# Cross-attention, selective-scan mixer and mixture-of-experts layer over eight batches

A Trainium2 kernel in raw Bass, and a series of changes to it. Each change is traced through the code, then its result is given.

The layer runs as stages in explicit blocks: `queries`, `attention`, `mixer_in`, `mixer_scan` and `experts`, each with one instruction stream per engine. In `queries` the vector engine normalises eight batches, PE transposes and projects them, and the scalar and pool engines meanwhile split each loaded `whole` entry into a rounded high part and its remainder. In `attention` PE makes scores one head ahead, transposes the probabilities through two `t_ps` slots, and weighs the values from a ring of `pt` slots filled by the scalar and vector engines. Within a block, order between engines and DMAs comes from counting semaphores: each `then_inc` raises a count, and a `wait_ge` elsewhere names the value that must have been reached.

## The inputs

The reference program's inputs, by name, type and shape:

~~~text
x: float32 [8, 128, 512]
ctx_1024: float32 [8, 2048, 512]
L0_xattn_Wq: float32 [512, 512]
L0_xattn_bq: float32 [512]
L0_xattn_Wk: float32 [512, 512]
L0_xattn_bk: float32 [512]
L0_xattn_Wv: float32 [512, 512]
L0_xattn_bv: float32 [512]
L0_xattn_Wo: float32 [512, 512]
L0_xattn_bo: float32 [512]
L0_attn_w_in: float32 [512, 2048]
L0_attn_b_in: float32 [2048]
L0_attn_w_conv: float32 [4, 1024]
L0_attn_b_conv: float32 [1024]
L0_attn_w_x: float32 [1024, 96]
L0_attn_w_dt: float32 [64, 1024]
L0_attn_A_log: float32 [1024, 16]
L0_attn_D: float32 [1024]
L0_attn_w_out: float32 [1024, 512]
L0_ffn_dw_kernel: float32 [512, 1, 3]
L0_ffn_dw_bias: float32 [512]
L0_ffn_pw_w: float32 [512, 512]
L0_ffn_pw_b: float32 [512]
L0_ffn_router_w: float32 [8, 512]
L0_ffn_router_b: float32 [8]
L0_ffn_expert_w: float32 [8, 512, 512]
L0_ffn_expert_b: float32 [8, 512]
L0_ffn_out_w: float32 [512, 512]
L0_ffn_out_b: float32 [512]
L0_ffn_norm_w: float32 [512]
L0_ffn_ff_down_w: float32 [128, 512]
L0_ffn_ff_down_b: float32 [128]
L0_ffn_ff_up_w: float32 [512, 128]
L0_ffn_ff_up_b: float32 [512]
~~~

## The kernel

This version passes the check below. Parts that the changes do not touch are left out, as marked.

~~~python
from contextlib import ExitStack
import concourse.bass as bass
from concourse import mybir
F32 = mybir.dt.float32
F32R = mybir.dt.float32r
U32 = mybir.dt.uint32
ALU = mybir.AluOpType
ACT = mybir.ActivationFunctionType
AX = mybir.AxisListType
P = 128
BANK = 512
B, L, D = 8, 128, 512
KC = D // P
T = B * L
SKV = 2048
H, DH = 16, 32
HG = P // DH
CH = SKV // BANK
KV = BANK // P
EPS = 1e-5
RING = 4
class Stage:
    def __init__(self, nc, ctx, prefix):
        self.nc, self.ctx, self.prefix = nc, ctx, prefix
    def sb(self, name, shape, dt=F32):
        return self.ctx.enter_context(self.nc.sbuf_tensor(f"{self.prefix}_{name}", shape, dt))
    def ps(self, name, shape):
        return self.ctx.enter_context(self.nc.psum_tensor(f"{self.prefix}_{name}", shape, F32))
    def sems(self, *names):
        return [self.ctx.enter_context(self.nc.semaphore(f"{self.prefix}_{n}")) for n in names]
def layer_norm_steps(eng, x, out, stats, mv, rstd, root_ready, var_ready, chain, done, b, base):
    eng.bn_stats(stats, x).then_inc(chain, 1)
    eng.wait_ge(chain, base + 1)
    eng.bn_aggr(mv, stats).then_inc(chain, 1)
    eng.wait_ge(chain, base + 2)
    eng.tensor_scalar(rstd, mv[:, 1:2], EPS, None, ALU.add).then_inc(var_ready, 1)
    eng.wait_ge(root_ready, b + 1)
    eng.reciprocal(rstd, rstd).then_inc(chain, 1)
    eng.wait_ge(chain, base + 3)
    eng.tensor_scalar(out, x, mv[:, 0:1], rstd, ALU.subtract, ALU.mult).then_inc(done, 1)
def queries(nc, x, wq_t, bq, ident_dram, to_split, q_scratch):
    with ExitStack() as ctx:
        st = Stage(nc, ctx, "q")
        xt = st.sb("x", [P, B, D])
        xn = st.sb("xn", [P, 2, D])
        xn_t = st.sb("xnT", [P, KC, T])
        w = st.sb("wq", [P, KC, D])
        bias = st.sb("bq", [P, KC])
        q_t = st.sb("qT", [P, B, KC, L])
        q_hi, q_lo = st.sb("q_hi", [P, B, KC, L], F32R), st.sb("q_lo", [P, B, KC, L], F32R)
        whole = st.sb("whole", [P, len(to_split), KC, BANK])
        ident = st.sb("ident", [P, P])
        stats = st.sb("stats", [P, B, 6])
        mv = st.sb("mv", [P, B, 2])
        rstd = st.sb("rstd", [P, B])
        tp = st.ps("tp", [P, 2, BANK])
        qp = st.ps("qp", [P, 4, BANK])
        x_in, w_in, chain, var_ready, root_ready, normed, turned, copied, q_made, q_out, hi_out, lo_out, stored = st.sems(
            "x_in", "w_in", "chain", "var_ready", "root_ready", "normed", "turned", "copied", "q_made",
            "q_out", "hi_out", "lo_out", "stored")
        whole_in = st.sems(*[f"whole_in{n}" for n in range(len(to_split))])
        split_hi, split_lo = st.sems("split_hi", "split_lo")
        block = ctx.enter_context(nc.Block())
        tile_of = lambda n: (slice(4 * (n // KC), 4 * (n // KC) + 4), n % KC)
        @block.sync
        def _(sp):
            def load_whole(n):
                sp.dma_start(whole[:, n], to_split[n][0]).then_inc(whole_in[n], 16)
            load_whole(0)
            sp.dma_start(xt[:], x.rearrange("b l d -> l b d")).then_inc(x_in, 16)
            load_whole(1)
            sp.dma_start(ident[:], ident_dram).then_inc(w_in, 16)
            sp.dma_start(w[:], wq_t).then_inc(w_in, 16)
            sp.dma_start(bias[:], bq).then_inc(w_in, 16)
            for n in range(2, len(to_split)):
                load_whole(n)
            for half in range(2):
                for m in range(KC):
                    bs = slice(B // 2 * half, B // 2 * (half + 1))
                    for part, (src, out) in enumerate(((q_hi, hi_out), (q_lo, lo_out))):
                        sp.wait_ge(out, KC * half + m + 1)
                        sp.dma_start(q_scratch[bs, part, m].rearrange("b p l -> p b l"),
                                     src[:, bs, m, :].bitcast(F32)).then_inc(stored, 16)
            sp.wait_ge(stored, 64 * KC)
        @block.scalar
        def _(act):
            def split(n):
                act.wait_ge(whole_in[n], 16)
                nc.scalar.copy(to_split[n][1], whole[:, n]).then_inc(split_hi, 1)
            split(0)
            for b in range(B):
                act.wait_ge(var_ready, b + 1)
                nc.scalar.activation(rstd[:, b:b + 1], rstd[:, b:b + 1], ACT.Sqrt).then_inc(root_ready, 1)
                if b in (1, 3, 5):
                    split((b + 1) // 2)
            for n in range(2 * KC):
                bs, m = tile_of(n)
                act.wait_ge(q_out, n + 1)
                nc.scalar.copy(q_hi[:, bs, m, :], q_t[:, bs, m, :]).then_inc(hi_out, 1)
        @block.gpsimd
        def _(pool):
            for n, (_, hi, lo) in enumerate(to_split):
                pool.wait_ge(split_hi, n + 1)
                nc.gpsimd.tensor_tensor(lo, whole[:, n], hi.bitcast(F32), ALU.subtract).then_inc(split_lo, 1)
        @block.vector
        def _(dve):
            def finish_norm(b):
                dve.wait_ge(turned, b + 1)
                dve.tensor_copy(xn_t[:, :, b * L:(b + 1) * L],
                                tp[:, b % 2, :].rearrange("p (k l) -> p k l", k=KC)).then_inc(copied, 1)
            def empty(n):
                bs, m = tile_of(n)
                dve.wait_ge(q_made, n + 1)
                dve.tensor_scalar(q_t[:, bs, m, :], qp[:, n % 4, :].rearrange("p (b l) -> p b l", l=L),
                                  bias[:, m:m + 1], float(DH) ** -0.5, ALU.add, ALU.mult).then_inc(q_out, 1)
            def rest(n):
                bs, m = tile_of(n)
                dve.wait_ge(hi_out, n + 1)
                dve.tensor_tensor(q_lo[:, bs, m, :], q_t[:, bs, m, :], q_hi[:, bs, m, :].bitcast(F32),
                                  ALU.subtract).then_inc(lo_out, 1)
            dve.wait_ge(x_in, 16)
            for b in range(B):
                if b >= 2:
                    dve.wait_ge(turned, b - 1)
                layer_norm_steps(dve, xt[:, b, :], xn[:, b % 2, :], stats[:, b, :], mv[:, b, :],
                                 rstd[:, b:b + 1], root_ready, var_ready, chain, normed, b, 3 * b)
                if b >= 1:
                    finish_norm(b - 1)
            finish_norm(B - 1)
            for n in range(2 * KC):
                empty(n)
                if n >= 1:
                    rest(n - 1)
            rest(2 * KC - 1)
        @block.tensor
        def _(pe):
            pe.wait_ge(w_in, 48)
            def project(n):
                g, m = n // KC, n % KC
                if n >= 4:
                    pe.wait_ge(q_out, n - 3)
                for k in range(KC):
                    mm = pe.matmul(qp[:, n % 4, :], w[:, k, m * P:(m + 1) * P], xn_t[:, k, g * BANK:(g + 1) * BANK],
                                   start=(k == 0), stop=(k == KC - 1))
                mm.then_inc(q_made, 1)
            for b in range(B):
                pe.wait_ge(normed, b + 1)
                if b >= 2:
                    pe.wait_ge(copied, b - 1)
                for k in range(KC):
                    mm = pe.transpose(tp[:, b % 2, k * L:(k + 1) * L], xn[:, b % 2, k * P:(k + 1) * P], ident[:])
                mm.then_inc(turned, 1)
                if b >= B // 2:
                    if b == B // 2:
                        pe.wait_ge(copied, B // 2)
                    project(b - B // 2)
            pe.wait_ge(copied, B)
            for n in range(KC, 2 * KC):
                project(n)
def attention(nc, ctx_t, wk, wv, c_hi, c_lo, bk, bv, ident_dram, q_scratch, k_scratch, a_scratch):
    S_RING, T_RING, PT_RING = 5, 2, 3
    with ExitStack() as ctx:
        st = Stage(nc, ctx, "a")
        (wk_hi, wk_lo), (wv_hi, wv_lo) = wk, wv
        raw = st.sb("raw", [P, KC, BANK])
        k_hi, k_lo = st.sb("k_hi", [P, 2, KC, BANK], F32R), st.sb("k_lo", [P, 2, KC, BANK], F32R)
        v = st.sb("v", [P, SKV // P, D])
        stack = st.sb("stack", [P, RING, SKV], F32R)
        q_stack = st.sb("q_stack", [P, H, L], F32R)
        probs = st.sb("probs", [P, 2, SKV])
        pt = st.sb("pt", [P, PT_RING, KV, L])
        out_t = st.sb("out_t", [P, KC, L])
        ident = st.sb("ident", [P, P])
        bias_k = st.sb("bias_k", [P, KC])
        bias_v = st.sb("bias_v", [P, D])
        mx = st.sb("mx", [P, 2, CH])
# ... lines 177 to 195 left out
        AHEAD = 2
# ... lines 197 to 201 left out
        PAIR_ACT, PAIR_DVE = 5, 3
        quarter = lambda r: slice(DH * r, DH * r + DH)
        @block.sync
        def _(sp):
            sp.dma_start(ident[:], ident_dram).then_inc(small_in, 16)
            sp.dma_start(bias_k[:], bk).then_inc(small_in, 16)
            sp.dma_start(bias_v[:], bv.partition_broadcast(P)).then_inc(small_in, 16)
# ... lines 209 to 241 left out
            def heads(b):
                for s in range(2):
                    sp.wait_ge(k_stored[s], 64 * b + 64)
                load_queries(b, slice(1, KC), q_rest_in)
                for h in range(RING, H):
                    sp.wait_ge(scored, CH * H * b + CH * (h - RING + 1))
                    load_stack(h)
                sp.wait_ge(out_ready, KC * b + KC)
                sp.dma_start(a_scratch[b], out_t[:]).then_inc(a_stored, 16)
            project(0, first=True)
            with sp.Fori(0, B - 2) as b:
# ... lines 253 to 259 left out
        def _(pool):
            def split(b, c):
                pool.wait_ge(split_hi, CH * b + c + 1)
                nc.gpsimd.tensor_tensor(c_lo[:, c % 2], raw[:], c_hi[:, c % 2].bitcast(F32),
                                        ALU.subtract).then_inc(split_lo, 1)
            with pool.Fori(0, B - 1) as b:
                for c in range(CH):
                    split(b, c)
            for c in range(CH - AHEAD):
                split(B - 1, c)
        @block.scalar
        def _(act):
# ... lines 272 to 278 left out
            def project(b, final, started):
                for c in range(CH):
                    if not (started and c == 0):
                        for m in range(KC):
                            round_k(b, c, m, started)
                    if c < (CH - AHEAD if final else CH - 1):
                        split_ahead(b, c)
# ... lines 286 to 289 left out
            def empty_pt(b, h, i):
                act.wait_ge(turned, CH * H * b + CH * h + i + 1)
                nc.scalar.copy(pt[:, pt_of(h, i)], t_ps[:, t_of(h, i), :].rearrange("p (j l) -> p j l", j=KV))\
                   .then_inc(pt_act, 1)
# ... lines 294 to 299 left out
            def heads(b, more):
                for h in range(H):
                    for i in range(CH - 1):
                        exponentials(b, h, i)
                    if h == H - 1 and more:
                        exponentials(b, h, CH - 1)
                        split_ahead(b, CH - 1)
                        round_k(b + 1, 0, 0)
                        round_k(b + 1, 0, 1)
                        empty_pt(b, h, 0)
                        round_k(b + 1, 0, 2)
                        empty_pt(b, h, 1)
                        round_k(b + 1, 0, 3)
                        empty_pt(b, h, 2)
                    else:
                        empty_pt(b, h, 0)
                        exponentials(b, h, CH - 1)
                        for i in act_copies(h)[1:]:
                            empty_pt(b, h, i)
# ... lines 319 to 326 left out
        def _(dve):
# ... lines 328 to 342 left out
            def project(b, started):
                for c in range(CH):
                    if not (started and c == 0):
                        for m in range(KC):
                            rest_of_k(b, c, m)
                    if started and c == 1:
                        dve.wait_ge(a_stored, 16 * b)
                    for j in range(KV):
                        if c == CH - 1 and j >= 2:
                            maxima(b, 0, 2 * j - 4)
                            maxima(b, 0, 2 * j - 3)
                        dve.wait_ge(projected, 32 * b + 8 * c + KC + j + 1)
                        dve.tensor_tensor(v[:, KV * c + j, :], v_tile(c, j), bias_v[:], ALU.add).then_inc(v_out, 1)
                negate_max(b, 0)
# ... lines 357 to 363 left out
            def empty_pt(b, h, i):
                dve.wait_ge(turned, CH * H * b + CH * h + i + 1)
                dve.tensor_copy(pt[:, pt_of(h, i)], t_ps[:, t_of(h, i), :].rearrange("p (j l) -> p j l", j=KV))\
                   .then_inc(pt_dve, 1)
# ... lines 368 to 402 left out
        def _(pe):
# ... lines 404 to 407 left out
            def project_k(b, c, m, started):
                if m == 0 and (started or c >= AHEAD):
                    pe.wait_ge(split_lo, CH * b + c - AHEAD + 1)
                if c >= 1:
                    pe.wait_ge(v_out, 16 * b + 4 * (c - 1) + m + 1)
                part = slice(m * P, (m + 1) * P)
                for k in range(KC):
                    mm = three(s_ps[:, tile_bank(m), :], wk_hi[:, k, part], wk_lo[:, k, part], c_hi[:, c % 2, k, :],
                               c_lo[:, c % 2, k, :], k == 0, k == KC - 1)
                mm.then_inc(projected, 1)
            def project_v(b, c, j):
                if c < CH - 1:
                    pe.wait_ge(klo_out, 16 * b + 4 * c + j + 1)
                elif j >= T_RING:
                    pe.wait_ge(v_out, 16 * b + 4 * c + j - T_RING + 1)
                part = slice(j * P, (j + 1) * P)
                for k in range(KC):
# ... lines 425 to 427 left out
            def project(b, started):
                for c in range(CH):
                    if not (started and c == 0):
                        for m in range(KC):
                            project_k(b, c, m, started)
                    for j in range(KV):
                        if c == CH - 1 and j == 2:
                            for i in range(CH):
                                scores(b, 0, i)
                        project_v(b, c, j)
                        if started and c == 0 and j < 2:
                            last_values(b - 1, j)
            def scores(b, h, i):
# ... lines 441 to 452 left out
                if item >= S_RING:
                    pe.wait_ge(exped, 64 * b + item - S_RING + 1)
                elif bank in [tile_bank(j) for j in range(KV)]:
                    j = [tile_bank(j) for j in range(KV)].index(bank)
# ... lines 457 to 459 left out
            def pt_ready(b, h, i):
                if i in act_copies(h):
                    pe.wait_ge(pt_act, PAIR_ACT * (H // 2 * b + h // 2) + len(act_copies(0)) * (h % 2) + i + 1)
                else:
                    place = i - 1 if h % 2 == 0 else PAIR_DVE
                    pe.wait_ge(pt_dve, PAIR_DVE * (H // 2 * b + h // 2) + place)
            def turn(b, h, i):
                pe.wait_ge(exped, 64 * b + 4 * h + i + 1)
                n = CH * h + i
                if n < T_RING:
                    pe.wait_ge(v_out, 16 * b + 14 + n + 1)
                else:
                    pt_ready(b, (n - T_RING) // CH, (n - T_RING) % CH)
                for j in range(KV):
                    col = i * BANK + j * P
                    mm = pe.transpose(t_ps[:, t_of(h, i), j * L:(j + 1) * L], probs[:, h % 2, col:col + P], ident[:])
                mm.then_inc(turned, 1)
            def weigh(b, h, i):
                p = h % HG
                pt_ready(b, h, i)
                if i == 0 and h >= HG and p == 0:
                    pe.wait_ge(out_ready, KC * b + h // HG)
                for j in range(KV):
                    mm = pe.matmul(o_ps[DH * p:DH * p + DH, :L], v[:, KV * i + j, DH * h:DH * h + DH],
                                   pt[:, pt_of(h, i), j, :], start=(i == 0 and j == 0),
                                   stop=(i == CH - 1 and j == KV - 1), tile_position=(0, DH * p))
                if i == CH - 1 and p == HG - 1:
                    pe.wait_ge(inv_ready, KC * b + h // HG + 1)
                    pe.transpose(o_ps[:, L:2 * L], inv_wide[:].rearrange("p h d -> p (h d)"), ident[:])\
                      .then_inc(inv_turned, 1)
            def last_values(b, half):
                if half == 0:
                    weigh(b, H - 1, 0)
                    turn(b, H - 1, 3)
                    weigh(b, H - 1, 1)
                else:
                    weigh(b, H - 1, 2)
                    weigh(b, H - 1, 3)
            def heads(b, more):
                for h in range(H):
                    def ahead(i):
                        if h + 1 < H:
                            scores(b, h + 1, i)
                        elif more:
                            pe.wait_ge(exped, 64 * b + CH * H + i - S_RING + 1)
                            project_k(b + 1, 0, i, True)
                    ahead(0)
                    if h >= 1:
                        weigh(b, h - 1, 0)
                        turn(b, h - 1, 3)
                        weigh(b, h - 1, 1)
                    ahead(1)
                    turn(b, h, 0)
                    ahead(2)
                    if h >= 1:
                        weigh(b, h - 1, 2)
                    turn(b, h, 1)
                    ahead(3)
                    if h >= 1:
                        weigh(b, h - 1, 3)
                    turn(b, h, 2)
            project(0, False)
            with pe.Fori(0, B - 1) as b:
                heads(b, True)
                project(b + 1, True)
            heads(B - 1, False)
            for half in range(2):
                last_values(B - 1, half)
DIN = 2 * D
DT = DIN // P
N, DTR, TW = 16, 64, 4
XD = DTR + 2 * N
G, BG = 2, B // 2
def mixer_in(nc, a_scratch, x, wo_t, bo, w_in, b_in, w_conv, b_conv, w_x, ident_dram, xres, u, gate, xd):
    with ExitStack() as ctx:
        st = Stage(nc, ctx, "m")
# ... lines 536 to 538 left out
        QUARTERS = 2 * DIN // BANK
# ... lines 540 to 542 left out
        wc = st.sb("wc", [P, DT, TW])
        bc = st.sb("bc", [P, DT])
        wx = st.sb("wx", [P, DT, XD])
        ident = st.sb("ident", [P, P])
        xn = st.sb("xn", [P, 2, D])
        xn_hi = st.sb("xn_hi", [P, B, KC, L], F32R)
        xn_lo = at[:].bitcast(F32R)
        PADDED = L + TW - 1
        xc = st.sb("xc", [P, 2, B, PADDED])
        acc = st.sb("acc", [P, 2, B, L])
        stats, mv, rstd = st.sb("stats", [P, B, 6]), st.sb("mv", [P, B, 2]), st.sb("rstd", [P, B])
        op = st.ps("op", [P, 2, BANK])
        tp = st.ps("tp", [P, 2, BANK])
        ip = st.ps("ip", [P, 4, BANK])
        (w_in_s, x_in, biased, o_made, added, chain, var_ready, root_ready, normed, turned, copied, i_made,
         i_out, taps, conv_done, u_done, padded, xd_made, xd_out, a_in, xn_rounded, wi_hi_out, wi_lo_out) = st.sems(
            "w_in", "x_in", "biased", "o_made", "added", "chain", "var_ready", "root_ready", "normed", "turned",
            "copied", "i_made", "i_out", "taps", "conv_done", "u_done", "padded", "xd_made", "xd_out",
            "a_in", "xn_rounded", "wi_hi_out", "wi_lo_out")
        wi_in = st.sems("wi_in0", "wi_in1")
        block = ctx.enter_context(nc.Block())
        @block.sync
        def _(sp):
            sp.dma_start(wo[:], wo_t).then_inc(a_in, 16)
            sp.dma_start(at[:], a_scratch.rearrange("b p m l -> p b m l")).then_inc(a_in, 16)
            sp.dma_start(ident[:], ident_dram).then_inc(a_in, 16)
            sp.dma_start(xres[:], x.rearrange("b l d -> l b d")).then_inc(x_in, 16)
            sp.dma_start(bo_all[:], bo.partition_broadcast(P)).then_inc(x_in, 16)
            for q in range(QUARTERS):
                if q == 2:
                    for dst, src in ((bi, b_in), (wc, w_conv), (bc, b_conv), (wx, w_x)):
                        sp.dma_start(dst[:], src).then_inc(w_in_s, 16)
                if q >= 2:
                    sp.wait_ge(wi_lo_out, q - 1)
                sp.dma_start(wi_raw[:, q % 2], w_in[:, :, q * BANK:(q + 1) * BANK]).then_inc(wi_in[q % 2], 16)
        @block.gpsimd
        def _(pool):
            nc.gpsimd.memset(xc[:, :, :, 0:TW - 1], 0.0).then_inc(padded, 1)
            pool.wait_ge(x_in, 32)
            for b in range(B):
                nc.gpsimd.tensor_tensor(xres[:, b, :], xres[:, b, :], bo_all[:], ALU.add).then_inc(biased, 1)
            for q in range(QUARTERS):
                pool.wait_ge(wi_hi_out, q + 1)
                nc.gpsimd.tensor_tensor(wi_lo[:, q % 2], wi_raw[:, q % 2], wi_hi[:, q % 2].bitcast(F32),
                                        ALU.subtract).then_inc(wi_lo_out, 1)
        @block.scalar
        def _(act):
            def round_w(q):
                act.wait_ge(wi_in[q % 2], 16 * (q // 2) + 16)
                if q >= 2:
                    act.wait_ge(i_made, G * KC * (q - 1))
                nc.scalar.copy(wi_hi[:, q % 2], wi_raw[:, q % 2]).then_inc(wi_hi_out, 1)
            def round_x(b):
                act.wait_ge(turned, b + 1)
                nc.scalar.copy(xn_hi[:, b], tp[:, b % 2, :].rearrange("p (k l) -> p k l", k=KC))\
                   .then_inc(xn_rounded, 1)
            for b in range(B):
                act.wait_ge(var_ready, b + 1)
                nc.scalar.activation(rstd[:, b:b + 1], rstd[:, b:b + 1], ACT.Sqrt).then_inc(root_ready, 1)
                if b >= 1:
                    round_x(b - 1)
# ... lines 604 to 606 left out
            act.wait_ge(w_in_s, 64)
            act.wait_ge(padded, 1)
            for c in range(2 * DT):
                if c in (KC, 2 * KC):
                    round_w(c // KC + 1)
                for g in range(G):
                    n = G * c + g
                    act.wait_ge(i_made, n + 1)
                    if c < DT:
                        if c >= 2 and g == 0:
                            act.wait_ge(conv_done, c - 1)
                        nc.scalar.activation(xc[:, c % 2, BG * g:BG * g + BG, TW - 1:],
                                             ip[:, n % 4, :].rearrange("p (b l) -> p b l", l=L), ACT.Identity,
                                             bias=bi[:, c:c + 1]).then_inc(i_out, 1)
                    else:
                        nc.scalar.activation(gate[:, c - DT, g * BANK:(g + 1) * BANK], ip[:, n % 4, :], ACT.Silu,
                                             bias=bi[:, c:c + 1]).then_inc(i_out, 1)
                if 1 <= c <= DT:
                    act.wait_ge(conv_done, c)
                    nc.scalar.activation(u[:, c - 1, :], acc[:, (c - 1) % 2].rearrange("p b l -> p (b l)"), ACT.Silu,
                                         bias=bc[:, c - 1:c]).then_inc(u_done, 1)
        @block.vector
        def _(dve):
            def finish_norm(b):
                dve.wait_ge(xn_rounded, b + 1)
                dve.tensor_tensor(xn_lo[:, b], tp[:, b % 2, :].rearrange("p (k l) -> p k l", k=KC),
                                  xn_hi[:, b].bitcast(F32), ALU.subtract).then_inc(copied, 1)
            for b in range(B):
                dve.wait_ge(o_made, b + 1)
# ... lines 636 to 638 left out
                if b >= 2:
                    dve.wait_ge(turned, b - 1)
                layer_norm_steps(dve, xres[:, b, :], xn[:, b % 2, :], stats[:, b, :], mv[:, b, :],
                                 rstd[:, b:b + 1], root_ready, var_ready, chain, normed, b, 3 * b)
# ... lines 643 to 646 left out
            for c in range(DT):
                dve.wait_ge(i_out, G * c + G)
                if c >= 2:
                    dve.wait_ge(u_done, c - 1)
                s = c % 2
                dve.tensor_scalar(acc[:, s], xc[:, s, :, TW - 1:TW - 1 + L], wc[:, c, TW - 1:TW], None,
                                  ALU.mult).then_inc(taps, 1)
                for k in range(TW - 1):
                    dve.wait_ge(taps, 3 * c + k + 1)
                    dve.scalar_tensor_tensor(out=acc[:, s], in0=xc[:, s, :, k:k + L], scalar=wc[:, c, k:k + 1],
                                             in1=acc[:, s], op0=ALU.mult, op1=ALU.add)\
                       .then_inc(conv_done if k == TW - 2 else taps, 1)
            for g in range(G):
                dve.wait_ge(xd_made, g + 1)
                dve.tensor_copy(xd[0:XD, g * BANK:(g + 1) * BANK], op[0:XD, g, :]).then_inc(xd_out, 1)
        @block.tensor
        def _(pe):
            pe.wait_ge(a_in, 48)
            def turn(b):
                pe.wait_ge(normed, b + 1)
                if b >= 2:
                    pe.wait_ge(copied, b - 1)
                for k in range(KC):
                    mm = pe.transpose(tp[:, b % 2, k * L:(k + 1) * L], xn[:, b % 2, k * P:(k + 1) * P], ident[:])
                mm.then_inc(turned, 1)
            for b in range(B):
                if b >= 2:
                    pe.wait_ge(added, b - 1)
                for k in range(KC):
                    mm = pe.matmul(op[:, b % 2, :], at[:, b, k, :], wo[:, k, :], start=(k == 0), stop=(k == KC - 1))
                mm.then_inc(o_made, 1)
                if b >= 1:
                    turn(b - 1)
            turn(B - 1)
            pe.wait_ge(copied, B)
            def x_dbl():
                pe.wait_ge(w_in_s, 64)
                pe.wait_ge(u_done, DT)
                for g in range(G):
                    for c in range(DT):
                        mm = pe.matmul(op[0:XD, g, :], wx[:, c, :], u[:, c, g * BANK:(g + 1) * BANK],
                                       start=(c == 0), stop=(c == DT - 1))
                    mm.then_inc(xd_made, 1)
            for c in range(2 * DT):
                for g in range(G):
                    n = G * c + g
                    if n >= 4:
                        pe.wait_ge(i_out, n - 3)
                    if c % KC == 0 and g == 0:
                        pe.wait_ge(wi_lo_out, c // KC + 1)
                    q, cols = c // KC % 2, slice(c % KC * P, (c % KC + 1) * P)
                    for k in range(KC):
# ... lines 699 to 706 left out
def mixer_scan(nc, w_dt, a_log, d_skip, ident_dram, bc_scratch, u, gate, xd):
    with ExitStack() as ctx:
        st = Stage(nc, ctx, "s")
        RS = 4
# ... lines 711 to 730 left out
        UN = 2
        STEPS, GROUP = UN * N, DT * N
        PAIRS = DT // UN
        @block.sync
        def _(sp):
            sp.dma_start(bc_scratch, xd[DTR:XD, :]).then_inc(bc_out, 16)
            for dst, src in ((wd[0:DTR, :], w_dt), (a_neg[:], a_log), (dsk[:], d_skip), (ident[:], ident_dram)):
                sp.dma_start(dst, src).then_inc(w_in, 16)
            sp.wait_ge(bc_out, 16)
            for g in range(G):
                for n in range(N):
                    if g >= 1:
                        sp.wait_ge(weighed, GROUP * g - N + n + 1)
                    rows = bc_scratch.rearrange("(r n) t -> r n t", n=N)[:, n, g * BANK:(g + 1) * BANK]
                    sp.dma_start(bc[:, :, n, :], rows.partition_broadcast(P)).then_inc(row_in[n], 16)
        @block.gpsimd
        def _(pool):
            nc.gpsimd.memset(decay[:], 0.0).then_inc(zeroed, 1)
            nc.gpsimd.memset(drive[:], 0.0).then_inc(zeroed, 1)
            pool.wait_ge(zeroed, 2)
            def step(g, pair, s):
                n = s % N
                if n == 0:
                    pool.wait_ge(du_out, DT * g + UN * pair + s // N + 1)
                if s < N:
                    pool.wait_ge(row_in[n], 16 * g + 16)
                pool.wait_ge(scanned, GROUP * g + STEPS * pair + s + 1)
                nc.gpsimd.tensor_tensor(drive[:, s % RS, :, 1:], by_batch(du[:, s // N]), by_batch(bc[:, 0, n, :]),
                                        ALU.mult).then_inc(driven, 1)
            for g in range(G):
                with pool.Fori(0, PAIRS) as pair:
                    for s in range(STEPS):
                        step(g, pair, s)
        @block.scalar
        def _(act):
            act.wait_ge(w_in, 64)
            nc.scalar.activation(a_neg[:], a_neg[:], ACT.Exp).then_inc(a_ready, 1)
            act.wait_ge(zeroed, 2)
            act.wait_ge(a_ready, 2)
            for g in range(G):
                for d in range(DT):
                    act.wait_ge(d_made, DT * g + d + 1)
                    nc.scalar.activation(delta[:, d, :], ps[:, d, :], ACT.Abs).then_inc(abs_out, 1)
                for d in range(DT):
                    act.wait_ge(abs_out, DT * g + d + 1)
                    nc.scalar.activation(delta[:, d, :], delta[:, d, :], ACT.Exp, scale=-1.0).then_inc(exp_out, 1)
                for d in range(DT):
                    act.wait_ge(exp_out, DT * g + d + 1)
                    nc.scalar.activation(delta[:, d, :], delta[:, d, :], ACT.Ln, bias=1.0).then_inc(log_out, 1)
                act.wait_ge(delta_out, DT * g + DT)
                with act.Fori(0, PAIRS) as pair:
                    for s in range(STEPS):
                        n, d = s % N, UN * pair + s // N
                        act.wait_ge(scanned, GROUP * g + STEPS * pair + s + 1)
                        nc.scalar.activation(decay[:, s % RS, :, 1:], by_batch(delta[:, d, :]), ACT.Exp,
                                             scale=a_neg[:, d, n:n + 1]).then_inc(decayed, 1)
        @block.vector
        def _(dve):
# ... lines 789 to 791 left out
            for g in range(G):
# ... lines 793 to 800 left out
                def scan(before, s):
# ... lines 802 to 805 left out
                    dve.tensor_tensor_scan(flat(state[:, s % RS]), flat(decay[:, s % RS]), flat(drive[:, s % RS]),
                                           0.0, ALU.mult, ALU.add).then_inc(scanned, 1)
                def weigh(before, s):
                    if s < N:
                        dve.wait_ge(row_in[s], 16 * g + 16)
                    dve.wait_ge(scanned, before + s + 1 + RS)
                    dve.wait_ge(summed, before + s + 1)
                    dve.tensor_tensor(seen[:, s % 2], state[:, s % RS, :, 1:], by_batch(bc[:, 1, s % N, :]),
                                      ALU.mult).then_inc(weighed, 1)
# ... lines 815 to 842 left out
        def _(pe):
            pe.wait_ge(w_in, 64)
            pe.transpose(ps[:, 7, :P], ident[:], ident[:]).then_inc(summed, 2)
            for g in range(G):
                cols = slice(g * BANK, (g + 1) * BANK)
                if g >= 1:
                    pe.wait_ge(y_out, DT * g)
                for d in range(DT):
                    pe.matmul(ps[:, d, :], wd[0:DTR, d * P:(d + 1) * P], xd[0:DTR, cols],
                              start=True, stop=True).then_inc(d_made, 1)
                pe.wait_ge(delta_out, DT * (g + 1))
                with pe.Fori(0, PAIRS) as pair:
                    for s in range(STEPS):
                        i, n = s // N, s % N
                        pe.wait_ge(weighed, GROUP * g + STEPS * pair + s + 1)
                        pe.matmul(ps[:, i, :], ident[:], flat(seen[:, s % 2]), start=(n == 0), stop=(n == N - 1))\
                          .then_inc(summed, 1)
E = 8
HID = D // 4
K3 = 3
def experts(nc, w, ident_dram, iota, xres, u, out):
    with ExitStack() as ctx:
# ... lines 865 to 874 left out
        PADDED = L + K3 - 1
# ... lines 876 to 916 left out
        NT = KC * G
        tile_of = lambda n: (n % KC, slice(n // KC * BANK, (n // KC + 1) * BANK))
        @block.sync
        def _(sp):
            sp.dma_start(wo[:], w["w_out"]).then_inc(first_in, 16)
            sp.dma_start(ident[:], ident_dram).then_inc(first_in, 16)
            sp.dma_start(ew_raw[:], w["ew"][0]).then_inc(ew_in, 16)
            loads = ((dw, w["dw"]), (dwb, w["dwb"]), (pw, w["pw"]),
                     (pwb, w["pwb"]), (rw, w["rw"]), (ow, w["ow"]), (owb, w["owb"]), (nw, w["nw"]), (fd, w["fd"]),
                     (fdb, w["fdb"]), (fu, w["fu"]), (numbers, iota.partition_broadcast(P)),
                     (rb, w["rb"].partition_broadcast(P)), (fub, w["fub"].partition_broadcast(P)))
            assert len(loads) == 14
            for dst, src in loads:
                sp.dma_start(dst[:] if dst is not fub else fub, src).then_inc(w_in, 16)
            def load_bias(e, s):
                sp.dma_start(eb[:, s, :], w["eb"][e].partition_broadcast(P)).then_inc(eb_in[s], 16)
            load_bias(0, 0)
            load_bias(1, 1)
            sp.wait_ge(ew_lo_out, 1)
            sp.dma_start(ew_raw[:], w["ew"][1]).then_inc(ew_in, 16)
            with sp.Fori(0, E // 2 - 1) as pair:
                for s in range(2):
                    sp.wait_ge(ew_lo_out, 2 * pair + s + 2)
                    sp.dma_start(ew_raw[:], w["ew"][2 * pair + 2 + s]).then_inc(ew_in, 16)
                    sp.wait_ge(pre_out, 2 * B * pair + B * s + B)
                    load_bias(2 * pair + 2 + s, s)
            for b in range(B):
                sp.wait_ge(fin_out, b + 1)
                sp.dma_start(out[b], xres[:, b, :]).then_inc(stored, 16)
            sp.wait_ge(stored, 16 * B)
        @block.gpsimd
        def _(pool):
            nc.gpsimd.memset(xf_t[:, :, :, 0:K3 - 1], 0.0).then_inc(padded, 1)
            nc.gpsimd.memset(ones[:], 1.0).then_inc(padded, 1)
            def rest_of_expert(e, s):
                pool.wait_ge(ew_hi_out, e + 1)
                nc.gpsimd.tensor_tensor(ew_lo[:, s], ew_raw[:], ew_hi[:, s].bitcast(F32), ALU.subtract)\
                    .then_inc(ew_lo_out, 1)
            for e in range(2):
                rest_of_expert(e, e)
            pool.wait_ge(w_in, 224)
            pool.wait_ge(normed, B)
            for b in range(B):
                nc.gpsimd.tensor_tensor(xres[:, b, :], xres[:, b, :], fub, ALU.add).then_inc(biased, 1)
            pool.wait_ge(made, B)
            nc.gpsimd.memset(comb[:], 0.0).then_inc(zeroed, 1)
            for n in range(NT):
                k, cols = tile_of(n)
                pool.wait_ge(x1_hi_out, n + 1)
                nc.gpsimd.tensor_tensor(x1_lo[:, k, cols], x1_t[:, k, cols], x1_hi(k, cols).bitcast(F32),
                                        ALU.subtract).then_inc(x1_lo_out, 1)
            with pool.Fori(0, E // 2 - 1) as pair:
                for s in range(2):
                    rest_of_expert(2 * pair + 2 + s, s)
        @block.scalar
        def _(act):
# ... lines 973 to 975 left out
            for b in range(B):
                act.wait_ge(var_ready, b + 1)
                nc.scalar.activation(rstd[:, b:b + 1], rstd[:, b:b + 1], ACT.Sqrt).then_inc(root_ready, 1)
                if b in (1, 4):
                    round_expert(b // 3, b // 3)
            act.wait_ge(w_in, 224)
            for n in range(NT):
                k, cols = tile_of(n)
# ... lines 984 to 1015 left out
        def _(dve):
            def finish_norm(b):
                dve.wait_ge(turned, b + 1)
                dve.tensor_copy(xf_t[:, :, b, K3 - 1:],
                                tp[:, b % 2, :].rearrange("p (k l) -> p k l", k=KC)).then_inc(copied, 1)
            def convolve(n):
                k, cols = tile_of(n)
                bs = slice(BG * (n // KC), BG * (n // KC) + BG)
                c = conv[:, k, cols].rearrange("p (b l) -> p b l", l=L)
                dve.tensor_scalar(c, xf_t[:, k, bs, K3 - 1:], dw[:, k, K3 - 1:K3], dwb[:, k:k + 1], ALU.mult,
                                  ALU.add).then_inc(taps, 1)
                for j in range(K3 - 1):
                    dve.wait_ge(taps, 2 * n + j + 1)
                    dve.scalar_tensor_tensor(out=c, in0=xf_t[:, k, bs, j:j + L], scalar=dw[:, k, j:j + 1], in1=c,
                                             op0=ALU.mult, op1=ALU.add).then_inc(conv_out if j else taps, 1)
            for b in range(B):
                dve.wait_ge(made, b + 1)
                dve.tensor_tensor(xres[:, b, :], xres[:, b, :], ps[:, b % 4, :], ALU.add).then_inc(added, 1)
                dve.wait_ge(added, b + 1)
                if b >= 2:
                    dve.wait_ge(turned, b - 1)
                layer_norm_steps(dve, xres[:, b, :], xn[:, b % 2, :], stats[:, b, :], mv[:, b, :],
                                 rstd[:, b:b + 1], root_ready, var_ready, chain, normed, b, 3 * b)
                if b >= 1:
                    finish_norm(b - 1)
                if b == BG:
                    dve.wait_ge(w_in, 224)
                    dve.wait_ge(padded, 2)
                    dve.wait_ge(copied, BG)
                if b >= BG:
                    convolve(b - BG)
            finish_norm(B - 1)
            dve.wait_ge(copied, B)
            for n in range(KC, NT):
                convolve(n)
# ... lines 1051 to 1104 left out
            for b in range(B):
                dve.wait_ge(turned, B + b + 1)
                dve.tensor_copy(comb_t[:, :, b * L:(b + 1) * L],
                                tp[:, b % 2, :].rearrange("p (k l) -> p k l", k=KC)).then_inc(copied, 1)
            def scale_group(g):
                dve.wait_ge(astep, 2 + g)
# ... lines 1111 to 1131 left out
        def _(pe):
            pe.wait_ge(first_in, 32)
            def turn(src, b, count, ready, value):
                pe.wait_ge(ready, value)
                if count >= 2:
                    pe.wait_ge(copied, count - 1)
                for k in range(KC):
                    mm = pe.transpose(tp[:, b % 2, k * L:(k + 1) * L], src[:, k * P:(k + 1) * P], ident[:])
                mm.then_inc(turned, 1)
            for b in range(B):
                if b >= 4:
# ... lines 1143 to 1150 left out
            for n in range(NT):
                k, cols = tile_of(n)
                if n % KC == 0:
                    pe.wait_ge(w_in, 224)
                    pe.wait_ge(conv_out, n + KC)
                if n >= 4:
# ... lines 1157 to 1231 left out
def layer(nc, a, out):
    q_scratch = nc.dram_tensor("q_scratch", (B, 2, KC, P, L), F32, kind="Internal").ap()
    k_scratch = nc.dram_tensor("k_scratch", (2, KC, P, SKV), F32, kind="Internal").ap()
    bc_scratch = nc.dram_tensor("bc_scratch", (2 * N, T), F32, kind="Internal").ap()
    a_scratch = nc.dram_tensor("a_scratch", (B, P, KC, L), F32, kind="Internal").ap()
# ... lines 1237 to 1244 left out
    with ExitStack() as ctx:
# ... lines 1246 to 1248 left out
        with nc.sbuf_tensor("l_gate", [P, DT, T], F32) as gate, nc.sbuf_tensor("l_xd", [P, T], F32) as xd:
# ... lines 1250 to 1284 left out
def kernel(**inputs):
# ... lines 1286 to 1290 left out
    drams = {n[3:]: nc.dram_tensor(n, a.shape, F32, kind="ExternalInput").ap() for n, a in arrays.items()}
    out = nc.dram_tensor("out", (B, L, D), F32, kind="ExternalOutput").ap()
# ... lines 1293 to 1296 left out
~~~

## The check

Each version is built for the chip and then run in the instruction-level simulator with its race detector on. The run must end, and the outputs must be finite and agree with the reference within bounds. A version can fail by a data race (a PSUM bank conflict among them), a semaphore race, a deadlock, NaN or inf, wrong values, a read of memory that it has not written, or a refusal by the build. The simulator fills memory that was never written with NaN and refuses most reads of bytes that still belong to an earlier tile.

## Change 1, to the kernel above

~~~diff
--- before.py
+++ after.py
@@ -87,7 +87,6 @@
             def split(n):
                 act.wait_ge(whole_in[n], 16)
                 nc.scalar.copy(to_split[n][1], whole[:, n]).then_inc(split_hi, 1)
-            split(0)
             for b in range(B):
                 act.wait_ge(var_ready, b + 1)
                 nc.scalar.activation(rstd[:, b:b + 1], rstd[:, b:b + 1], ACT.Sqrt).then_inc(root_ready, 1)
@@ -158,7 +157,7 @@
             for n in range(KC, 2 * KC):
                 project(n)
 def attention(nc, ctx_t, wk, wv, c_hi, c_lo, bk, bv, ident_dram, q_scratch, k_scratch, a_scratch):
-    S_RING, T_RING, PT_RING = 5, 2, 3
+    S_RING, T_RING, PT_RING = 5, 2, 4
     with ExitStack() as ctx:
         st = Stage(nc, ctx, "a")
         (wk_hi, wk_lo), (wv_hi, wv_lo) = wk, wv
@@ -489,8 +488,8 @@
                       .then_inc(inv_turned, 1)
             def last_values(b, half):
                 if half == 0:
+                    turn(b, H - 1, 3)
                     weigh(b, H - 1, 0)
-                    turn(b, H - 1, 3)
                     weigh(b, H - 1, 1)
                 else:
                     weigh(b, H - 1, 2)
@@ -505,19 +504,14 @@
                             project_k(b + 1, 0, i, True)
                     ahead(0)
                     if h >= 1:
-                        weigh(b, h - 1, 0)
                         turn(b, h - 1, 3)
-                        weigh(b, h - 1, 1)
-                    ahead(1)
-                    turn(b, h, 0)
-                    ahead(2)
-                    if h >= 1:
-                        weigh(b, h - 1, 2)
-                    turn(b, h, 1)
-                    ahead(3)
+                    for i in range(CH - 1):
+                        ahead(i + 1)
+                        if h >= 1:
+                            weigh(b, h - 1, i)
+                        turn(b, h, i)
                     if h >= 1:
                         weigh(b, h - 1, 3)
-                    turn(b, h, 2)
             project(0, False)
             with pe.Fori(0, B - 1) as b:
                 heads(b, True)
~~~

The change drops the opening `split(0)` from the scalar queue in `queries`, enlarges `PT_RING` to 4, and moves each `turn` one `weigh` earlier in `attention`. Two things are to be checked: whether every `to_split` entry has its high part written before the pool's matching `split_hi` wait passes, and whether each `pt` slot is weighed before `empty_pt` refills it.

In `queries` an entry's high part is written by `nc.scalar.copy(to_split[n][1], whole[:, n]).then_inc(split_hi, 1)`. The pool reads entry `n` after `pool.wait_ge(split_hi, n + 1)`. Without the opening call, the scalar queue runs `split((b + 1) // 2)` at `b` of 1, 3 and 5, which writes entries 1, 2 and 3 and makes three increments.

The first increment belongs to entry 1, yet it brings `split_hi` to 1 and releases the pool's `n` of 0. The pool's `tensor_tensor` then reads `to_split[0][1]`, which no instruction in the block has written. There is a second fault: the pool's `n` of 3 waits for 4, and the count stops at 3. The pool meets that three entries later, so the unwritten read comes first.

In `attention`, PE issues `weigh(b, h - 1, i)` before `turn(b, h, i)`, whose `turned` count releases `empty_pt(b, h, i)`. At most four items are then live in four `pt` slots, so that place holds. The version reads memory that it has not written.

Verdict: it reads memory that it has not written, or goes out of bounds.

Result: the version read memory that it had not written, or went out of bounds.

~~~text
RuntimeError: Attempt to read data for sbuf tensor p_wk_hi (id: 6) accessed memory that's uninitialized
~~~

## Change 2, to the kernel above

~~~diff
--- before.py
+++ after.py
@@ -91,8 +91,8 @@
             for b in range(B):
                 act.wait_ge(var_ready, b + 1)
                 nc.scalar.activation(rstd[:, b:b + 1], rstd[:, b:b + 1], ACT.Sqrt).then_inc(root_ready, 1)
-                if b in (1, 3, 5):
-                    split((b + 1) // 2)
+                if b % 2 == 1:
+                    split(b // 2)
             for n in range(2 * KC):
                 bs, m = tile_of(n)
                 act.wait_ge(q_out, n + 1)
@@ -158,7 +158,7 @@
             for n in range(KC, 2 * KC):
                 project(n)
 def attention(nc, ctx_t, wk, wv, c_hi, c_lo, bk, bv, ident_dram, q_scratch, k_scratch, a_scratch):
-    S_RING, T_RING, PT_RING = 5, 2, 3
+    S_RING, T_RING, PT_RING = 5, 2, 4
     with ExitStack() as ctx:
         st = Stage(nc, ctx, "a")
         (wk_hi, wk_lo), (wv_hi, wv_lo) = wk, wv
@@ -489,8 +489,8 @@
                       .then_inc(inv_turned, 1)
             def last_values(b, half):
                 if half == 0:
+                    turn(b, H - 1, 3)
                     weigh(b, H - 1, 0)
-                    turn(b, H - 1, 3)
                     weigh(b, H - 1, 1)
                 else:
                     weigh(b, H - 1, 2)
@@ -505,19 +505,14 @@
                             project_k(b + 1, 0, i, True)
                     ahead(0)
                     if h >= 1:
-                        weigh(b, h - 1, 0)
                         turn(b, h - 1, 3)
-                        weigh(b, h - 1, 1)
-                    ahead(1)
-                    turn(b, h, 0)
-                    ahead(2)
-                    if h >= 1:
-                        weigh(b, h - 1, 2)
-                    turn(b, h, 1)
-                    ahead(3)
+                    for i in range(CH - 1):
+                        ahead(i + 1)
+                        if h >= 1:
+                            weigh(b, h - 1, i)
+                        turn(b, h, i)
                     if h >= 1:
                         weigh(b, h - 1, 3)
-                    turn(b, h, 2)
             project(0, False)
             with pe.Fori(0, B - 1) as b:
                 heads(b, True)
~~~

The change issues `split(b // 2)` at each odd `b` in `queries` with the opening `split(0)` kept, sets `PT_RING` to 4, and reorders `turn` and `weigh` in `attention`. Two things are to be checked: whether the pool's `split_hi` wait of `n + 1` implies that entry `n` of `to_split` is split, and whether each `pt` slot is weighed before `empty_pt` refills it.

`split(0)` runs once ahead of the loop, and `split(b // 2)` at `b` of 1, 3, 5 and 7 gives 0, 1, 2 and 3. That makes five increments of `split_hi`, and entry 0 is written twice. The opening copy brings the count to 1, the pool's `n` of 0 passes, and its `tensor_tensor` reads `to_split[0][1]`. At `b` of 1 the scalar queue writes those bytes again, after waits on `var_ready` and `whole_in[0]` only.

No wait in `queries` names `split_lo`, and the vector engine behind `var_ready` waits on nothing from the pool. So no line orders the pool's read before the second write, which is a data race. The rewrite stores equal values, but its increment also releases `n` of 1 while `split(1)` stands at `b` of 3, and that would harm a chip. The race is met first, because that increment exists only once the second write has been made.

In `attention`, `weigh(b, h - 1, i)` precedes `turn(b, h, i)`, and four slots hold one head's four items, so refills are safe.

Verdict: it fails with a data race.

Result: the version failed with a data race.

~~~text
RaceCondition: Single-core race (core 0)
WRITE(p_wk_hi) without proper synchronization with prior op READ(p_wk_hi) which is Pool instruction #6, but this WRITE is only synchronized with Pool instructions through #4.
Prior Instruction I-140 :  PL TensorTensor wait:S[q_split_hi]>=1 out=[dt.float32r@p_wk_lo_set:[[2048, 128], [1, 2048]]] in=[dt.float32@q_whole_set:[[8192, 128], [1, 2048]], dt.float32@p_wk_hi_set:[[2048, 128], [1, 2048]]] op=AluOpType.subtract  update:S[q_split_lo]++1
Current Instruction I-102 : ACT TensorCopy wait:S[q_whole_in0]>=16 out=[dt.float32r@p_wk_hi_set:[[2048, 128], [1, 2048]]] in=[dt.float32@q_whole_set:[[8192, 128], [1, 2048]]]  update:S[q_split_hi]++1
~~~

## Change 3, to the kernel above

This one passes the check and is taken as given; some later changes start from it.

~~~diff
--- before.py
+++ after.py
@@ -158,7 +158,7 @@
             for n in range(KC, 2 * KC):
                 project(n)
 def attention(nc, ctx_t, wk, wv, c_hi, c_lo, bk, bv, ident_dram, q_scratch, k_scratch, a_scratch):
-    S_RING, T_RING, PT_RING = 5, 2, 3
+    S_RING, T_RING, PT_RING = 5, 2, 4
     with ExitStack() as ctx:
         st = Stage(nc, ctx, "a")
         (wk_hi, wk_lo), (wv_hi, wv_lo) = wk, wv
@@ -489,8 +489,8 @@
                       .then_inc(inv_turned, 1)
             def last_values(b, half):
                 if half == 0:
+                    turn(b, H - 1, 3)
                     weigh(b, H - 1, 0)
-                    turn(b, H - 1, 3)
                     weigh(b, H - 1, 1)
                 else:
                     weigh(b, H - 1, 2)
@@ -505,19 +505,14 @@
                             project_k(b + 1, 0, i, True)
                     ahead(0)
                     if h >= 1:
-                        weigh(b, h - 1, 0)
                         turn(b, h - 1, 3)
-                        weigh(b, h - 1, 1)
-                    ahead(1)
-                    turn(b, h, 0)
-                    ahead(2)
-                    if h >= 1:
-                        weigh(b, h - 1, 2)
-                    turn(b, h, 1)
-                    ahead(3)
+                    for i in range(CH - 1):
+                        ahead(i + 1)
+                        if h >= 1:
+                            weigh(b, h - 1, i)
+                        turn(b, h, i)
                     if h >= 1:
                         weigh(b, h - 1, 3)
-                    turn(b, h, 2)
             project(0, False)
             with pe.Fori(0, B - 1) as b:
                 heads(b, True)
@@ -555,10 +550,12 @@
         tp = st.ps("tp", [P, 2, BANK])
         ip = st.ps("ip", [P, 4, BANK])
         (w_in_s, x_in, biased, o_made, added, chain, var_ready, root_ready, normed, turned, copied, i_made,
-         i_out, taps, conv_done, u_done, padded, xd_made, xd_out, a_in, xn_rounded, wi_hi_out, wi_lo_out) = st.sems(
+         i_out, taps, conv_done, u_done, padded, xd_made, xd_out, a_in, xn_rounded, wi_hi_out, wi_lo_out,
+         at_late) = st.sems(
             "w_in", "x_in", "biased", "o_made", "added", "chain", "var_ready", "root_ready", "normed", "turned",
             "copied", "i_made", "i_out", "taps", "conv_done", "u_done", "padded", "xd_made", "xd_out",
-            "a_in", "xn_rounded", "wi_hi_out", "wi_lo_out")
+            "a_in", "xn_rounded", "wi_hi_out", "wi_lo_out",
+            "at_late")
         wi_in = st.sems("wi_in0", "wi_in1")
         block = ctx.enter_context(nc.Block())
         @block.sync
~~~

## Change 4, on top of change 3

~~~diff
--- before.py
+++ after.py
@@ -55,9 +55,11 @@
         rstd = st.sb("rstd", [P, B])
         tp = st.ps("tp", [P, 2, BANK])
         qp = st.ps("qp", [P, 4, BANK])
-        x_in, w_in, chain, var_ready, root_ready, normed, turned, copied, q_made, q_out, hi_out, lo_out, stored = st.sems(
-            "x_in", "w_in", "chain", "var_ready", "root_ready", "normed", "turned", "copied", "q_made",
+        w_in, chain, var_ready, root_ready, normed, turned, copied, q_made, q_out, hi_out, lo_out, stored = st.sems(
+            "w_in", "chain", "var_ready", "root_ready", "normed", "turned", "copied", "q_made",
             "q_out", "hi_out", "lo_out", "stored")
+        x_in = st.sems("x_in0", "x_in1")
+        ident_in, = st.sems("ident_in")
         whole_in = st.sems(*[f"whole_in{n}" for n in range(len(to_split))])
         split_hi, split_lo = st.sems("split_hi", "split_lo")
         block = ctx.enter_context(nc.Block())
@@ -66,13 +68,14 @@
         def _(sp):
             def load_whole(n):
                 sp.dma_start(whole[:, n], to_split[n][0]).then_inc(whole_in[n], 16)
-            load_whole(0)
-            sp.dma_start(xt[:], x.rearrange("b l d -> l b d")).then_inc(x_in, 16)
-            load_whole(1)
-            sp.dma_start(ident[:], ident_dram).then_inc(w_in, 16)
+            for half in range(2):
+                bs = slice(B // 2 * half, B // 2 * (half + 1))
+                sp.dma_start(xt[:, bs], x[bs].rearrange("b l d -> l b d")).then_inc(x_in[half], 16)
+                if half == 0:
+                    sp.dma_start(ident[:], ident_dram).then_inc(ident_in, 16)
             sp.dma_start(w[:], wq_t).then_inc(w_in, 16)
             sp.dma_start(bias[:], bq).then_inc(w_in, 16)
-            for n in range(2, len(to_split)):
+            for n in range(len(to_split)):
                 load_whole(n)
             for half in range(2):
                 for m in range(KC):
@@ -91,8 +94,8 @@
             for b in range(B):
                 act.wait_ge(var_ready, b + 1)
                 nc.scalar.activation(rstd[:, b:b + 1], rstd[:, b:b + 1], ACT.Sqrt).then_inc(root_ready, 1)
-                if b in (1, 3, 5):
-                    split((b + 1) // 2)
+                if b >= 4:
+                    split(b - 4)
             for n in range(2 * KC):
                 bs, m = tile_of(n)
                 act.wait_ge(q_out, n + 1)
@@ -118,8 +121,9 @@
                 dve.wait_ge(hi_out, n + 1)
                 dve.tensor_tensor(q_lo[:, bs, m, :], q_t[:, bs, m, :], q_hi[:, bs, m, :].bitcast(F32),
                                   ALU.subtract).then_inc(lo_out, 1)
-            dve.wait_ge(x_in, 16)
-            for b in range(B):
+            for b in range(B):
+                if b % (B // 2) == 0:
+                    dve.wait_ge(x_in[b // (B // 2)], 16)
                 if b >= 2:
                     dve.wait_ge(turned, b - 1)
                 layer_norm_steps(dve, xt[:, b, :], xn[:, b % 2, :], stats[:, b, :], mv[:, b, :],
@@ -127,6 +131,7 @@
                 if b >= 1:
                     finish_norm(b - 1)
             finish_norm(B - 1)
+            dve.wait_ge(w_in, 32)
             for n in range(2 * KC):
                 empty(n)
                 if n >= 1:
@@ -134,7 +139,7 @@
             rest(2 * KC - 1)
         @block.tensor
         def _(pe):
-            pe.wait_ge(w_in, 48)
+            pe.wait_ge(ident_in, 16)
             def project(n):
                 g, m = n // KC, n % KC
                 if n >= 4:
@@ -153,6 +158,7 @@
                 if b >= B // 2:
                     if b == B // 2:
                         pe.wait_ge(copied, B // 2)
+                        pe.wait_ge(w_in, 32)
                     project(b - B // 2)
             pe.wait_ge(copied, B)
             for n in range(KC, 2 * KC):
@@ -561,8 +567,12 @@
         @block.sync
         def _(sp):
             sp.dma_start(wo[:], wo_t).then_inc(a_in, 16)
-            sp.dma_start(at[:], a_scratch.rearrange("b p m l -> p b m l")).then_inc(a_in, 16)
-            sp.dma_start(ident[:], ident_dram).then_inc(a_in, 16)
+            for half in range(2):
+                bs = slice(B // 2 * half, B // 2 * (half + 1))
+                sp.dma_start(at[:, bs], a_scratch[bs].rearrange("b p m l -> p b m l"))\
+                  .then_inc(at_late if half else a_in, 16)
+                if half == 0:
+                    sp.dma_start(ident[:], ident_dram).then_inc(a_in, 16)
             sp.dma_start(xres[:], x.rearrange("b l d -> l b d")).then_inc(x_in, 16)
             sp.dma_start(bo_all[:], bo.partition_broadcast(P)).then_inc(x_in, 16)
             for q in range(QUARTERS):
@@ -667,6 +677,8 @@
                     mm = pe.transpose(tp[:, b % 2, k * L:(k + 1) * L], xn[:, b % 2, k * P:(k + 1) * P], ident[:])
                 mm.then_inc(turned, 1)
             for b in range(B):
+                if b == B // 2:
+                    pe.wait_ge(at_late, 16)
                 if b >= 2:
                     pe.wait_ge(added, b - 1)
                 for k in range(KC):
~~~

The change loads `xt` and `at` in halves, gives `ident` its own semaphore in `queries`, moves the `whole` loads last, and issues `split(b - 4)` from `b` of 4. Two things are to be checked: whether the pool's `split_hi` wait of `n + 1` implies that entry `n` of `to_split` is split, and whether the `ident_in`, `w_in` and `at_late` waits cover every read of their loads.

The version it starts from calls `split(0)` ahead of the loop, and this diff leaves that line in place. `split(b - 4)` at `b` of 4 to 7 then gives entries 0, 1, 2 and 3, so there are five increments and entry 0 is written twice. The opening copy brings `split_hi` to 1, and the pool's `n` of 0 reads `to_split[0][1]`. At `b` of 4 the scalar queue writes the same buffer after waiting on `var_ready` and `whole_in[0]`. The pool's finish is counted in `split_lo`, which no line of `queries` awaits, so read and rewrite race.

The rewrite carries equal values, but its increment to 2 also releases `n` of 1 before `split(1)` at `b` of 5, a fault a chip would suffer. It follows the second write, so the race is met first.

At the second place, `ident_in` at 16 precedes PE's transposes, and `w_in` at 32 precedes `project` and `empty`. `a_in` reaches 48 with `wo`, half of `at` and `ident`; `at_late` precedes batch 4. These waits cover their loads.

Verdict: it fails with a data race.

Result: the version failed with a data race.

~~~text
RaceCondition: Single-core race (core 0)
WRITE(p_wk_hi) without proper synchronization with prior op READ(p_wk_hi) which is Pool instruction #6, but this WRITE is only synchronized with Pool instructions through #4.
Prior Instruction I-141 :  PL TensorTensor wait:S[q_split_hi]>=1 out=[dt.float32r@p_wk_lo_set:[[2048, 128], [1, 2048]]] in=[dt.float32@q_whole_set:[[8192, 128], [1, 2048]], dt.float32@p_wk_hi_set:[[2048, 128], [1, 2048]]] op=AluOpType.subtract  update:S[q_split_lo]++1
Current Instruction I-109 : ACT TensorCopy wait:S[q_whole_in0]>=16 out=[dt.float32r@p_wk_hi_set:[[2048, 128], [1, 2048]]] in=[dt.float32@q_whole_set:[[8192, 128], [1, 2048]]]  update:S[q_split_hi]++1
~~~

## Change 5, on top of change 3

~~~diff
--- before.py
+++ after.py
@@ -55,9 +55,10 @@
         rstd = st.sb("rstd", [P, B])
         tp = st.ps("tp", [P, 2, BANK])
         qp = st.ps("qp", [P, 4, BANK])
-        x_in, w_in, chain, var_ready, root_ready, normed, turned, copied, q_made, q_out, hi_out, lo_out, stored = st.sems(
-            "x_in", "w_in", "chain", "var_ready", "root_ready", "normed", "turned", "copied", "q_made",
+        w_in, chain, var_ready, root_ready, normed, turned, copied, q_made, q_out, hi_out, lo_out, stored = st.sems(
+            "w_in", "chain", "var_ready", "root_ready", "normed", "turned", "copied", "q_made",
             "q_out", "hi_out", "lo_out", "stored")
+        x_in = st.sems("x_in0", "x_in1")
         whole_in = st.sems(*[f"whole_in{n}" for n in range(len(to_split))])
         split_hi, split_lo = st.sems("split_hi", "split_lo")
         block = ctx.enter_context(nc.Block())
@@ -66,10 +67,12 @@
         def _(sp):
             def load_whole(n):
                 sp.dma_start(whole[:, n], to_split[n][0]).then_inc(whole_in[n], 16)
+            for half in range(2):
+                bs = slice(B // 2 * half, B // 2 * (half + 1))
+                sp.dma_start(xt[:, bs], x[bs].rearrange("b l d -> l b d")).then_inc(x_in[half], 16)
+            sp.dma_start(ident[:], ident_dram).then_inc(w_in, 16)
             load_whole(0)
-            sp.dma_start(xt[:], x.rearrange("b l d -> l b d")).then_inc(x_in, 16)
             load_whole(1)
-            sp.dma_start(ident[:], ident_dram).then_inc(w_in, 16)
             sp.dma_start(w[:], wq_t).then_inc(w_in, 16)
             sp.dma_start(bias[:], bq).then_inc(w_in, 16)
             for n in range(2, len(to_split)):
@@ -87,12 +90,11 @@
             def split(n):
                 act.wait_ge(whole_in[n], 16)
                 nc.scalar.copy(to_split[n][1], whole[:, n]).then_inc(split_hi, 1)
-            split(0)
             for b in range(B):
                 act.wait_ge(var_ready, b + 1)
                 nc.scalar.activation(rstd[:, b:b + 1], rstd[:, b:b + 1], ACT.Sqrt).then_inc(root_ready, 1)
-                if b in (1, 3, 5):
-                    split((b + 1) // 2)
+                if b % 2 == 1:
+                    split(b // 2)
             for n in range(2 * KC):
                 bs, m = tile_of(n)
                 act.wait_ge(q_out, n + 1)
@@ -118,8 +120,9 @@
                 dve.wait_ge(hi_out, n + 1)
                 dve.tensor_tensor(q_lo[:, bs, m, :], q_t[:, bs, m, :], q_hi[:, bs, m, :].bitcast(F32),
                                   ALU.subtract).then_inc(lo_out, 1)
-            dve.wait_ge(x_in, 16)
-            for b in range(B):
+            for b in range(B):
+                if b % (B // 2) == 0:
+                    dve.wait_ge(x_in[b // (B // 2)], 16)
                 if b >= 2:
                     dve.wait_ge(turned, b - 1)
                 layer_norm_steps(dve, xt[:, b, :], xn[:, b % 2, :], stats[:, b, :], mv[:, b, :],
@@ -561,8 +564,12 @@
         @block.sync
         def _(sp):
             sp.dma_start(wo[:], wo_t).then_inc(a_in, 16)
-            sp.dma_start(at[:], a_scratch.rearrange("b p m l -> p b m l")).then_inc(a_in, 16)
-            sp.dma_start(ident[:], ident_dram).then_inc(a_in, 16)
+            for half in range(2):
+                bs = slice(B // 2 * half, B // 2 * (half + 1))
+                sp.dma_start(at[:, bs], a_scratch[bs].rearrange("b p m l -> p b m l"))\
+                  .then_inc(at_late if half else a_in, 16)
+                if half == 0:
+                    sp.dma_start(ident[:], ident_dram).then_inc(a_in, 16)
             sp.dma_start(xres[:], x.rearrange("b l d -> l b d")).then_inc(x_in, 16)
             sp.dma_start(bo_all[:], bo.partition_broadcast(P)).then_inc(x_in, 16)
             for q in range(QUARTERS):
@@ -667,6 +674,8 @@
                     mm = pe.transpose(tp[:, b % 2, k * L:(k + 1) * L], xn[:, b % 2, k * P:(k + 1) * P], ident[:])
                 mm.then_inc(turned, 1)
             for b in range(B):
+                if b == B // 2:
+                    pe.wait_ge(at_late, 16)
                 if b >= 2:
                     pe.wait_ge(added, b - 1)
                 for k in range(KC):
~~~

The change loads `xt` and `at` in halves, moves the first `whole` loads after `ident`, and replaces the scalar queue's splits with `split(b // 2)` at odd `b`. Two things are to be checked: whether the pool's `split_hi` wait of `n + 1` implies that entry `n` of `to_split` is split, and whether `a_in` and `at_late` together cover each half of `at` before its matmuls.

The scalar queue now calls `split(b // 2)` at `b` of 1, 3, 5 and 7, which is entries 0, 1, 2 and 3, each once and in order. The Trainium skill's page "PSUM — Partial Sum Buffer" calls the ScalarE queue strict FIFO, so increment `n + 1` of `split_hi` comes from entry `n`. The pool's waits run from 1 to 4 and there are four increments: every wait is met, and each high part is written once before it is read.

In `mixer_in`, `a_in` receives 16 each from `wo`, `at[:, 0:4]` and `ident`, and `pe.wait_ge(a_in, 48)` needs all three. The second half of `at` posts `at_late`, and PE waits for 16 at `b` of 4, before the first matmul that reads `at[:, 4]`. `xn_lo` reuses these bytes, but `finish_norm(b)` follows `turn(b)`, which PE issues after the matmuls of batch `b`.

In `queries`, `x_in[0]` is awaited at `b` of 0 and `x_in[1]` at `b` of 4, matching the halves of `xt`. `ident`, `w` and `bias` still bring `w_in` to 48.

Verdict: it passes the check.

Result: the version passed the check.

## Change 6, on top of change 5

~~~diff
--- before.py
+++ after.py
@@ -59,6 +59,7 @@
             "w_in", "chain", "var_ready", "root_ready", "normed", "turned", "copied", "q_made",
             "q_out", "hi_out", "lo_out", "stored")
         x_in = st.sems("x_in0", "x_in1")
+        ident_in, = st.sems("ident_in")
         whole_in = st.sems(*[f"whole_in{n}" for n in range(len(to_split))])
         split_hi, split_lo = st.sems("split_hi", "split_lo")
         block = ctx.enter_context(nc.Block())
@@ -70,12 +71,11 @@
             for half in range(2):
                 bs = slice(B // 2 * half, B // 2 * (half + 1))
                 sp.dma_start(xt[:, bs], x[bs].rearrange("b l d -> l b d")).then_inc(x_in[half], 16)
-            sp.dma_start(ident[:], ident_dram).then_inc(w_in, 16)
-            load_whole(0)
-            load_whole(1)
+                if half == 0:
+                    sp.dma_start(ident[:], ident_dram).then_inc(ident_in, 16)
             sp.dma_start(w[:], wq_t).then_inc(w_in, 16)
             sp.dma_start(bias[:], bq).then_inc(w_in, 16)
-            for n in range(2, len(to_split)):
+            for n in range(len(to_split)):
                 load_whole(n)
             for half in range(2):
                 for m in range(KC):
@@ -93,8 +93,8 @@
             for b in range(B):
                 act.wait_ge(var_ready, b + 1)
                 nc.scalar.activation(rstd[:, b:b + 1], rstd[:, b:b + 1], ACT.Sqrt).then_inc(root_ready, 1)
-                if b % 2 == 1:
-                    split(b // 2)
+                if b >= 4:
+                    split(b - 4)
             for n in range(2 * KC):
                 bs, m = tile_of(n)
                 act.wait_ge(q_out, n + 1)
@@ -130,6 +130,7 @@
                 if b >= 1:
                     finish_norm(b - 1)
             finish_norm(B - 1)
+            dve.wait_ge(w_in, 32)
             for n in range(2 * KC):
                 empty(n)
                 if n >= 1:
@@ -137,7 +138,7 @@
             rest(2 * KC - 1)
         @block.tensor
         def _(pe):
-            pe.wait_ge(w_in, 48)
+            pe.wait_ge(ident_in, 16)
             def project(n):
                 g, m = n // KC, n % KC
                 if n >= 4:
@@ -156,6 +157,7 @@
                 if b >= B // 2:
                     if b == B // 2:
                         pe.wait_ge(copied, B // 2)
+                        pe.wait_ge(w_in, 32)
                     project(b - B // 2)
             pe.wait_ge(copied, B)
             for n in range(KC, 2 * KC):
@@ -564,12 +566,8 @@
         @block.sync
         def _(sp):
             sp.dma_start(wo[:], wo_t).then_inc(a_in, 16)
-            for half in range(2):
-                bs = slice(B // 2 * half, B // 2 * (half + 1))
-                sp.dma_start(at[:, bs], a_scratch[bs].rearrange("b p m l -> p b m l"))\
-                  .then_inc(at_late if half else a_in, 16)
-                if half == 0:
-                    sp.dma_start(ident[:], ident_dram).then_inc(a_in, 16)
+            sp.dma_start(at[:], a_scratch.rearrange("b p m l -> p b m l")).then_inc(a_in, 16)
+            sp.dma_start(ident[:], ident_dram).then_inc(a_in, 16)
             sp.dma_start(xres[:], x.rearrange("b l d -> l b d")).then_inc(x_in, 16)
             sp.dma_start(bo_all[:], bo.partition_broadcast(P)).then_inc(x_in, 16)
             for q in range(QUARTERS):
@@ -674,8 +672,6 @@
                     mm = pe.transpose(tp[:, b % 2, k * L:(k + 1) * L], xn[:, b % 2, k * P:(k + 1) * P], ident[:])
                 mm.then_inc(turned, 1)
             for b in range(B):
-                if b == B // 2:
-                    pe.wait_ge(at_late, 16)
                 if b >= 2:
                     pe.wait_ge(added, b - 1)
                 for k in range(KC):
~~~

The change gives `ident` the semaphore `ident_in`, moves all `whole` loads after `wq` and `bias`, issues `split(b - 4)` from `b` of 4, and loads `at` whole again. Two things are to be checked: whether `w_in` at 32 precedes every read of `w` and `bias`, and whether the `n`-th `split_hi` increment still belongs to entry `n` of `to_split`.

Only the loads of `w` and `bias` now increment `w_in`, 16 each, so 32 requires both. `w` is read in `project` alone. Its first call stands at `b` of 4, behind `pe.wait_ge(w_in, 32)`, and the calls after the loop come later on the same queue. `bias` is read in `empty`, and every `empty` follows the vector engine's `dve.wait_ge(w_in, 32)`. The transposes read `ident`, whose one load brings `ident_in` to the 16 that PE awaits first.

`split(b - 4)` at `b` of 4, 5, 6 and 7 names entries 0, 1, 2 and 3, with no other call of `split`. Each copy waits for its own `whole_in[n]`, and the strict-FIFO scalar queue performs them in that order. The increments 1 to 4 therefore match the pool's waits of `n + 1` one for one. SP issues every `whole` load before its first wait, so none of these copies is starved.

In `mixer_in`, `wo`, the whole of `at` and `ident` give `a_in` its 48, and neither an increment nor a wait names `at_late`.

Verdict: it passes the check.

Result: the version passed the check.
